# A change to a kernel

A Trainium2 kernel in raw Bass. Each change is traced through the code before it is run; then its result is given, and at the end why.

## The inputs

From the reference program:

~~~python
kernel_name = 'mk_flamingo_gated_d2_seqx_r8_4375a6'
~~~

The reference program's inputs, by name, type and shape:

~~~text
x: float32 [16, 56, 128]
ctx_1024: float32 [16, 1500, 128]
mask_BxS2_bf0: bool [16, 1500]
g_xattn: float32 [2]
g_ffn: float32 [2]
L0_xattn_Wq: float32 [128, 1024]
L0_xattn_Wkv: float32 [128, 2048]
L0_xattn_Wout: float32 [1024, 128]
L0_xattn_bout: float32 [128]
L0_ffn_gate_w: float32 [8, 128]
L0_ffn_gate_b: float32 [8]
L0_ffn_w1: float32 [8, 128, 128]
L0_ffn_b1: float32 [8, 128]
L0_ffn_w2: float32 [8, 128, 128]
L0_ffn_b2: float32 [8, 128]
L0_ffn_w3: float32 [8, 128, 128]
L0_ffn_b3: float32 [8, 128]
L1_xattn_Wq: float32 [128, 128]
L1_xattn_bq: float32 [128]
L1_xattn_Wkv: float32 [128, 256]
L1_xattn_bkv: float32 [256]
L1_xattn_Wout: float32 [128, 128]
L1_xattn_bout: float32 [128]
L1_ffn_P_w: float32 [64, 128]
L1_ffn_U1: float32 [12, 64]
L1_ffn_U2: float32 [12, 64]
L1_ffn_U3: float32 [12, 64]
L1_ffn_W1: float32 [12, 128, 128]
L1_ffn_W2: float32 [12, 128, 128]
L1_ffn_b2: float32 [12, 128]
~~~

## The kernel

This version passes the check below. Parts that the changes do not touch are left out, as marked.

~~~python
from contextlib import ExitStack
import concourse.bass as bass
from concourse import mybir
F32 = mybir.dt.float32
F32R = mybir.dt.float32r
BF16 = mybir.dt.bfloat16
U8 = mybir.dt.uint8
ALU = mybir.AluOpType
ACT = mybir.ActivationFunctionType
AX = mybir.AxisListType.X
P = 128
B, SQ, SK, D = 16, 56, 1500, 128
TOK = B * SQ
NT = TOK // P
HALVES = ((0, 4), (4, 3))
H = 16
DH0 = 64
DH1 = D // H
EPS = 1e-5
BIG = 1e30
KPQ = -(-SK // SQ)
LASTQ = SK - (KPQ - 1) * SQ
QG = 8
NG = SQ // QG
GK = QG * KPQ
CK = GK // 2
UNITS = ((0, 2), (2, 2), (4, 2), (6, 1))
NU = len(UNITS)
SLOTS = 2
KT = 12
SKP = KT * P
HG = 4
GH = H // HG
GROWS = GH * DH1
MASK_ROW = 3 * GROWS
MAX_ROW = MASK_ROW + 1
QCOLS = GH * SQ
PAIRS = H // 2
PQ = 2 * SQ
KC = 3
VH = DH1 + 1
VW = 168
# ... lines 43 to 47 left out
def raw(ap):
    return ap.bitcast(F32)
def build(nc, a, out):
    ctx = ExitStack()
    with ctx:
        def sem(name):
            return ctx.enter_context(nc.semaphore(name))
        def sb(name, shape, dt=F32, scope=ctx):
            return scope.enter_context(nc.sbuf_tensor(name, shape, dt))
        bank = [ctx.enter_context(nc.psum_tensor(f"bank{i}", [P, 512], F32)) for i in range(4)]
        wide = [ctx.enter_context(nc.psum_tensor(f"wide{i}", [P, 2, 512], F32)) for i in range(2)]
        PS = [bank[0][:, :], bank[1][:, :], bank[2][:, :], bank[3][:, :],
# ... lines 60 to 72 left out
        ctxT = [sb(f"ctxT{s}", [P, SKP]) for s in range(SLOTS)]
        rows = sb("rows", [1, 2 * D + E0])
        wq1 = sb("wq1", [P, D])
        wk1 = sb("wk1", [P, D])
        wv1 = sb("wv1", [P, D])
# ... lines 78 to 84 stand in the diff
        one = ExitStack()
        qk = sb("qk", [P, TOK * H], scope=one)
        G = sb("G", [P, H, D], scope=one)
        M = sb("M", [P, H, D], scope=one)
# ... lines 89 to 110 left out
        acc0 = sb("acc0", [P, NT, D], scope=moe)
# ... lines 112 to 116 left out
        cwT = sb("cwT", [E0, TOK], scope=moe)
        moe.close()
        one.close()
        early = ExitStack()
        wq0 = sb("wq0", [DH0, H, D], scope=early)
# ... lines 122 to 142 stand in the diff
        four = ExitStack()
        f1 = sb("f1", [P, E1, D], scope=four)
        f2 = sb("f2", [P, E1, D], scope=four)
# ... lines 146 to 148 left out
        oT = sb("oT", [P, TOK], scope=four)
        den = sb("den", [H, TOK], scope=four)
        rden = sb("rden", [H, TOK], scope=four)
        xaT = sb("xaT", [PADDR, TOK], scope=four)
# ... lines 153 to 157 left out
        C = sb("C", [P, NT * 3, E1], scope=four)
# ... lines 159 to 168 left out
        small_loaded = sem("small_loaded")
        ffn0_loaded = sem("ffn0_loaded")
        ffn1_loaded = sem("ffn1_loaded")
        ctxT_loaded = [sem(f"ctxT_loaded{s}") for s in range(SLOTS)]
# ... lines 173 to 175 left out
        pool_done = sem("pool_done")
        const_done = sem("const_done")
# ... lines 178 to 192 left out
        x_new = sem("x_new")
        gate_done, gate_sub, gate_exp = sem("gate_done"), sem("gate_sub"), sem("gate_exp")
        cw_done, cwT_done, cwT_kept = sem("cw_done"), sem("cwT_done"), sem("cwT_kept")
        b3_done, b3_kept = sem("b3_done"), sem("b3_kept")
# ... lines 197 to 209 stand in the diff
        st_done, exp1_done = sem("st_done"), sem("exp1_done")
        pv_done, pv_bank_free = sem("pv_done"), sem("pv_bank_free")
        oT_loaded, oT_done = sem("oT_loaded"), sem("oT_done")
# ... lines 213 to 218 left out
        hg_done, hT_done, hT_kept = sem("hg_done"), sem("hT_done"), sem("hT_kept")
        out_done = sem("out_done")
# ... lines 221 to 228 stand in the diff
            sp.dma_start(x[:, :, :], a["x"]).then_inc(x_loaded, 16)
# ... lines 230 to 242 stand in the diff
            with sp.Fori(0, B // SLOTS - 1) as i:
                for s in range(SLOTS):
                    b = i * SLOTS + s
                    sp.wait_ge(s0_done, (b + 1) * NU)
                    sp.dma_start(ctxT[s][:, :], a["ctxT"][bass.ds(b + SLOTS, 1)].rearrange("o p n -> (o p) n")).then_inc(ctxT_loaded[s], 16)
                    sp.wait_ge(ac_done, (b + 1) * NU)
                    sp.dma_start(ctxn[s][:, :, :], a["ctxn"][bass.ds(b + SLOTS, 1)].rearrange("o p c d -> (o p) c d")).then_inc(ctxn_loaded[s], 16)
# ... lines 250 to 309 stand in the diff
            sp.wait_ge(pv_bank_free, B + 1)
            for h in range(H):
                g, hh = h // 3, h % 3
                row = 32 * (g % 4) + hh * VH
                col = 168 * (g // 4) + hh * SQ
                dst = oT[h * DH1:(h + 1) * DH1, :].rearrange("p (b q) -> p b q", b=B)
                ddn = den[h:h + 1, :].rearrange("p (b q) -> p b q", b=B)
                sp.dma_start(dst, pv[row:row + DH1, :, col:col + SQ]).then_inc(oT_loaded, 16)
                sp.dma_start(ddn, pv[row + DH1:row + VH, :, col:col + SQ]).then_inc(oT_loaded, 16)
            for n, (t0, nt) in enumerate(HALVES):
                sp.wait_ge(x_new, 3 * 2 + n + 1)
                sp.dma_start(out[:, t0:t0 + nt, :], x[:, t0:t0 + nt, :]).then_inc(out_done, 16)
            sp.wait_ge(out_done, 32)
        @block.gpsimd
        def _(pool):
            nc.gpsimd.memset(qstack[:, :, :, :, :].bitcast(F32), 0.0).then_inc(pool_done, 1)
            pool.wait_ge(pool_done, 1)
            nc.gpsimd.memset(qstack[MASK_ROW:MASK_ROW + 1, :, :, :, :].bitcast(F32), 1.0).then_inc(pool_done, 1)
            pool.wait_ge(pool_done, 2)
# ... lines 329 to 332 left out
            pool.wait_ge(qk_kept[0], H)
            pool.wait_ge(qk_kept[1], H)
            for s in range(SLOTS):
                nc.gpsimd.tensor_copy(qslot[s][:, :], qk[:, s * SQ * H:(s + 1) * SQ * H]).then_inc(qslot_done, 1)
            with pool.Fori(0, B // SLOTS - 1) as i:
                for s in range(SLOTS):
# ... lines 339 to 344 stand in the diff
                pe.wait_ge(xn_done, n + 1)
                for j, (t0, nt) in enumerate(HALVES):
                    for t in range(nt):
                        mm = pe.transpose(PS[4 + j][:, t * P:(t + 1) * P], xn[:, t0 + t, :], ident[:, :])
                    mm.then_inc(xnT_done, 1)
            def add_row(psum, row, n, stop=True):
                return pe.matmul(psum, ones_row[:, :], row, start=False, stop=stop)
            pe.wait_ge(w0_loaded, 64)
            for j in range(4):
                if j >= 2:
                    pe.wait_ge(g_kept, j - 1)
                for h in range(4):
                    mm = pe.matmul(PS[j % 2][:, h * D:(h + 1) * D], wq0[:, 4 * j + h, :], wk0[:, 4 * j + h, :], start=True, stop=True)
                mm.then_inc(g_done, 1)
            for j in range(4):
                if j >= 2:
                    pe.wait_ge(m_kept, j - 1)
                for h in range(4):
                    mm = pe.matmul(PS[2 + j % 2][:, h * D:(h + 1) * D], wv0[:, 4 * j + h, :], wo0[:, 4 * j + h, :], start=True, stop=True)
                mm.then_inc(m_done, 1)
# ... lines 365 to 374 left out
            def scores0(n, u, s):
                first, cnt = UNITS[u]
                for g in range(cnt):
# ... lines 378 to 380 left out
                    dst = PS[n % 2][:, g * 256:g * 256 + GK]
                    keys = ctxT[s][:, 0:KPQ * SQ].rearrange("p (t i) -> p i t", i=SQ)[:, i0:i0 + QG, :]
                    pe.matmul(dst, qslot[s][:, i0 * H:(i0 + QG) * H], keys, start=True, stop=False)
                    mm = pe.matmul(dst, pick[:, :], blockm[:, kind, :], start=False, stop=True)
                mm.then_inc(s0_done, 1)
            def transposes0(u, par):
                first, cnt = UNITS[u]
                for g in range(cnt):
                    for c in range(2):
                        mm = pe.transpose(PS[2 + par][0:CK, (2 * g + c) * P:(2 * g + c + 1) * P],
                                          p0[par][:, g, c * CK:(c + 1) * CK], ident[:, :])
                mm.then_inc(p0T_done, 1)
            def values0(u, par, s):
                first, cnt = UNITS[u]
                for g in range(cnt):
                    for c in range(2):
                        mm = pe.matmul(PS[4 + 2 * par][:, g * P:(g + 1) * P], ctxn[s][:, 2 * (first + g) + c, :],
# ... lines 398 to 433 left out
            def project_out(n, weight_of, lhs_of, count, row):
                for j, (t0, nt) in enumerate(HALVES):
                    for t in range(nt):
                        dst = PS[j][:, t * P:(t + 1) * P]
                        for h in range(count):
                            pe.matmul(dst, lhs_of(t0 + t, h), weight_of(h), start=(h == 0), stop=False)
                        mm = add_row(dst, row, D)
# ... lines 441 to 447 left out
            for t in range(NT):
                pe.matmul(PS[6][:, t * E0:(t + 1) * E0], xT[:, t * P:(t + 1) * P], gwT[:, :], start=True, stop=False)
                mm = add_row(PS[6][:, t * E0:(t + 1) * E0], rows[:, 2 * D:2 * D + E0], E0)
            mm.then_inc(gate_done, 1)
# ... lines 452 to 464 left out
            def layer3(s):
                t0, w = width(s)
                pe.wait_ge(l2_kept, s + 1)
                if s >= 2:
                    pe.wait_ge(l3_kept, s - 1)
# ... lines 470 to 475 stand in the diff
            layer1(1)
            layer2(0)
            pe.wait_ge(cw_done, 1)
            for j, (t0, nt) in enumerate(HALVES):
                for t in range(nt):
                    mm = pe.transpose(PS[6 + j][0:E0, t * P:(t + 1) * P], cw[:, t0 + t, :], ident[:, :])
                mm.then_inc(cwT_done, 1)
            pe.wait_ge(cwT_kept, 2)
            for j, (t0, nt) in enumerate(HALVES):
                for t in range(nt):
                    mm = pe.matmul(PS[6 + j][:, t * P:(t + 1) * P], cwT[:, (t0 + t) * P:(t0 + t + 1) * P], b3[:, :], start=True, stop=True)
                mm.then_inc(b3_done, 1)
            for s in range(NS):
                if s + 2 < NS:
                    layer1(s + 2)
# ... lines 491 to 522 stand in the diff
                for g in range(HG):
                    mm = pe.matmul(wide[t % 2][:, g // 2, (g % 2) * QCOLS:(g % 2 + 1) * QCOLS],
                                   kstack[s][:, g, t * P:(t + 1) * P], qs[s][:, g, :, :], start=True, stop=True)
                mm.then_inc(st_done, 1)
            def values1(s, t):
                for g in range(PG):
                    heads = 3 if g < 5 else 1
                    pcols = p1[t % 3][:, :, :].rearrange("p a c -> p (a c)")[:, 3 * g * SQ:(3 * g + heads) * SQ]
                    mm = pe.matmul(PVB[32 * (g % 4):32 * (g % 4) + 32, 168 * (g // 4):168 * (g // 4) + heads * SQ],
# ... lines 532 to 561 stand in the diff
                            if t + 2 == KT:
                                pe.wait_ge(c_loaded[1 - s], 64 * (i + s + 1))
                            scores1(1 - s, t + 2 - KT)
                        if t == 0:
# ... lines 566 to 583 stand in the diff
            pe.wait_ge(rden_done, 1)
            for j in range(2):
                pe.matmul(PS[2 + j][:, 0:448], spread[:, :], rden[:, j * 448:(j + 1) * 448], start=True, stop=True).then_inc(spread_done, 1)
            pe.wait_ge(oT_done, 1)
            project_out(1, lambda h: wo1[:, :], lambda t, h: oT[:, t * P:(t + 1) * P], 1, rows[:, D:2 * D])
# ... lines 589 to 594 left out
            for t in range(NT):
                mm = pe.matmul(PS[2][:, t * 3 * E1:(t + 1) * 3 * E1], xaT[:, t * P:(t + 1) * P], uT[:, :], start=True, stop=True)
            mm.then_inc(z_done, 1)
# ... lines 598 to 605 left out
            pe.wait_ge(x_new, 6)
            mixture(0, xT, f1)
            pe.wait_ge(C_done, 1)
            for j, (t0, nt) in enumerate(HALVES):
                for t in range(nt):
                    mm = pe.transpose(PS[j][0:E1, t * P:(t + 1) * P], C[:, 3 * (t0 + t) + 2, :], ident[:, :])
                mm.then_inc(c3T_done, 1)
            pe.wait_ge(c3T_kept, 2)
            for j, (t0, nt) in enumerate(HALVES):
                for t in range(nt):
                    mm = pe.matmul(PS[j][:, t * P:(t + 1) * P], c3T[:, (t0 + t) * P:(t0 + t + 1) * P], fb2[:, :], start=True, stop=True)
                mm.then_inc(fb_done, 1)
            pe.wait_ge(hg_done, 1)
            for j, (t0, nt) in enumerate(HALVES):
                for t in range(nt):
                    mm = pe.transpose(PS[2 + j][:, t * P:(t + 1) * P], hg[:, t0 + t, :], ident[:, :])
                mm.then_inc(hT_done, 1)
# ... lines 623 to 625 left out
        def _(act):
            def norm_parts(n):
                act.wait_ge(var_done, n + 1)
                nc.scalar.activation(sd[:, :], mv[:, :, 1], ACT.Sqrt, bias=eps[:, 0:1]).then_inc(sd_done, 1)
                act.wait_ge(xnT_done, 2 * n + 2)
                nc.scalar.copy(xT[:, 512:TOK], PS[5][:, 0:TOK - 512]).then_inc(xT_done, 1)
            for j in range(4):
# ... lines 633 to 641 stand in the diff
            def exp0(u, par, n):
                first, cnt = UNITS[u]
                act.wait_ge(max0_done, n + 1)
                for g in range(cnt):
                    ins = nc.scalar.activation(p0[par][:, g, :], PS[par][:, g * 256:g * 256 + GK], ACT.Exp,
                                               bias=nmax0[:, par, g:g + 1], accum_out=psum0[:, par, g:g + 1])
                ins.then_inc(exp0_done, 1)
            def body0(i, last):
                for k in range(SLOTS * NU):
                    n = i * (SLOTS * NU) + k
                    if not (last and k + 2 >= SLOTS * NU):
# ... lines 653 to 657 left out
                    nc.scalar.copy(qk[:, bass.ds(start, cnt * P)], PS[4 + 2 * (k % 2)][:, 0:cnt * P]).then_inc(ac_kept, 1)
# ... lines 659 to 666 left out
            def relu1(s):
# ... lines 668 to 671 left out
                nc.scalar.activation(h1[s % 2][:, 0:w], PS[s % 2][:, 0:w], ACT.Relu, bias=b12[:, 0, s // 2:s // 2 + 1]).then_inc(l1_kept, 1)
            def relu2(s):
                w = HALVES[s % 2][1] * P
                act.wait_ge(l2_done, s + 1)
# ... lines 676 to 681 stand in the diff
            relu2(0)
            for s in range(NS):
                if s + 2 < NS:
# ... lines 685 to 702 stand in the diff
                    for t in range(KT):
# ... lines 704 to 710 stand in the diff
            norm_parts(3)
            for j in range(2):
# ... lines 713 to 716 left out
            for j, (t0, nt) in enumerate(HALVES):
                act.wait_ge(c3T_done, j + 1)
                nc.scalar.copy(c3T[:, t0 * P:(t0 + nt) * P], PS[j][0:E1, 0:nt * P]).then_inc(c3T_kept, 1)
            for j, (t0, nt) in enumerate(HALVES):
                act.wait_ge(fb_done, j + 1)
                nc.scalar.copy(y2[:, t0:t0 + nt, :].rearrange("p t d -> p (t d)"), PS[j][:, 0:nt * P]).then_inc(fb_kept, 1)
            act.wait_ge(mix_kept, NT * 3)
            nc.scalar.activation(hg[:, :, :], y1[:, :, :], ACT.Gelu).then_inc(hg_done, 1)
            for j, (t0, nt) in enumerate(HALVES):
                act.wait_ge(hT_done, j + 1)
                nc.scalar.copy(hT[:, t0 * P:(t0 + nt) * P], PS[2 + j][:, 0:nt * P]).then_inc(hT_kept, 1)
        @block.vector
        def _(dve):
            steps = [0]
            def link(ins):
                steps[0] += 1
                ins.then_inc(v_step, 1)
                dve.wait_ge(v_step, steps[0])
            def layernorm(n):
# ... lines 736 to 742 left out
                link(nc.vector.reciprocal(rstd[:, :], sd[:, :]))
                for t in range(NT):
                    ins = nc.vector.tensor_scalar(xn[:, t, :], x[:, t, :], mv[:, t, 0:1], rstd[:, t:t + 1], ALU.subtract, ALU.mult)
# ... lines 746 to 750 left out
                return ap.unsqueeze(2).to_broadcast([P, ap.shape[1], n])
            link(nc.vector.memset(eps[:, :], EPS))
# ... lines 753 to 766 stand in the diff
            def max0(u, par, n):
                cnt = UNITS[u][1]
                dve.wait_ge(s0_done, n + 1)
                nc.vector.tensor_reduce(nmax0[:, par, 0:cnt], PS[par].rearrange("p (g k) -> p g k", g=2)[:, 0:cnt, 0:GK],
                                        AX, ALU.max, negate=True).then_inc(max0_done, 1)
            def norm0(u, par, n):
# ... lines 773 to 776 left out
                for g in range(cnt):
                    ins = nc.vector.tensor_scalar(p0[par][:, g, :], p0[par][:, g, :], rsum0[:, par, g:g + 1], None, ALU.mult)
# ... lines 779 to 782 left out
                nc.vector.tensor_copy(p0T[par][:, 0:cnt, :, :].rearrange("p g c q -> p (g c q)"),
                                      PS[2 + par][0:CK, 0:cnt * 256]).then_inc(p0T_kept, 1)
# ... lines 785 to 795 stand in the diff
            with dve.Fori(0, B // SLOTS - 1) as i:
                body0(i, False)
            body0(B // SLOTS - 1, True)
            def residual(src_of, n, gate):
                for j, (t0, nt) in enumerate(HALVES):
                    ins = nc.vector.scalar_tensor_tensor(out=x[:, t0:t0 + nt, :].rearrange("p t d -> p (t d)"),
                                                         in0=src_of(j, t0, nt), scalar=tg[:, gate:gate + 1],
                                                         in1=x[:, t0:t0 + nt, :].rearrange("p t d -> p (t d)"),
                                                         op0=ALU.mult, op1=ALU.add)
                    ins.then_inc(x_new, 1)
                dve.wait_ge(x_new, 2 * n + 2)
# ... lines 807 to 814 left out
            nc.vector.tensor_tensor(probs[:, :, :], logits, bc(top0[:, :], E0), ALU.subtract).then_inc(gate_sub, 1)
# ... lines 816 to 829 left out
            link(nc.vector.tensor_tensor(cw[:, :, :], pick0[:, :, :], probs[:, :, 0:1].to_broadcast([P, NT, E0]), ALU.mult))
            link(nc.vector.scalar_tensor_tensor(out=left[:, :, :], in0=pick0[:, :, :], scalar=-2.0, in1=left[:, :, :], op0=ALU.mult, op1=ALU.add))
            first_largest(left[:, :, :], pick0[:, :, :], top0[:, :], E0, order0)
            link(nc.vector.tensor_tensor(pick0[:, :, :], pick0[:, :, :], probs[:, :, 1:2].to_broadcast([P, NT, E0]), ALU.mult))
            nc.vector.tensor_tensor(cw[:, :, :], cw[:, :, :], pick0[:, :, :], ALU.add).then_inc(cw_done, 1)
            for j, (t0, nt) in enumerate(HALVES):
                dve.wait_ge(cwT_done, j + 1)
# ... lines 837 to 843 stand in the diff
                if s >= 2:
                    dve.wait_ge(l3_kept, s - 1)
                for t in range(nt):
                    ins = nc.vector.scalar_tensor_tensor(out=acc0[:, t0 + t, :], in0=PS[4 + s % 2][:, t * P:(t + 1) * P],
# ... lines 848 to 878 stand in the diff
                nc.vector.tensor_reduce(mx3[:, pair, c:c + 1], (PS[1], PS[2])[m % 2][0:PQ, :], AX, ALU.max).then_inc(m1_kept, 1)
            def turn_max(b):
                dve.wait_ge(m1_kept, (b + 1) * NM)
                nc.vector.tensor_reduce(negm[0:PQ, 0:PAIRS].bitcast(F32R), mx3[:, :, :], AX, ALU.max, negate=True).then_inc(negm_done, 1)
                dve.wait_ge(negm_done, b + 1)
                nc.vector.transpose(negmT[:, :], negm[:, :]).then_inc(negmT_done, 1)
            def keep_pv(b):
                dve.wait_ge(pv_done, (b + 1) * KT)
# ... lines 887 to 918 stand in the diff
            dve.wait_ge(oT_loaded, 16 * H * 2)
            nc.vector.reciprocal(rden[:, :], den[:, :]).then_inc(rden_done, 1)
            for j in range(2):
                dve.wait_ge(spread_done, j + 1)
                half = oT[:, j * 448:(j + 1) * 448]
                link(nc.vector.tensor_tensor(half, half, PS[2 + j][:, 0:448], ALU.mult))
            nc.vector.tensor_scalar(oT[:, :], oT[:, :], bcol[:, 2:3], None, ALU.add).then_inc(oT_done, 1)
            dve.wait_ge(o_done, 4)
            residual(lambda j, t0, nt: PS[j][:, 0:nt * P], 2, 2)
# ... lines 928 to 932 left out
            nc.vector.tensor_tensor(zl[:, :, :], z[:, :, :], bc(top2[:, :], E1), ALU.subtract).then_inc(zsub_done, 1)
# ... lines 934 to 945 left out
            nc.vector.tensor_tensor(C[:, :, :], C[:, :, :], bc(top1[:, :], E1), ALU.mult).then_inc(C_done, 1)
            dve.wait_ge(C_done, 1)
            def mix(which, dst):
                for n in range(NT * 3):
# ... lines 950 to 952 left out
                    for e in range(4):
                        first = which == 0 and e4 == 0 and e == 0
                        coef = C[:, 3 * t + which, 4 * e4 + e:4 * e4 + e + 1]
                        src = PS[4 + m % 4][:, e * D:(e + 1) * D]
                        if first:
                            ins = nc.vector.tensor_scalar(dst[:, t, :], src, coef, None, ALU.mult)
                        else:
                            ins = nc.vector.scalar_tensor_tensor(out=dst[:, t, :], in0=src, scalar=coef, in1=dst[:, t, :], op0=ALU.mult, op1=ALU.add)
# ... lines 961 to 974 left out
    ctxT = np.zeros((B, P, SKP), ctx.dtype)
# ... lines 976 to 1030 left out
~~~

## The check

Each version is built for the chip and then run in the instruction-level simulator with its race detector on. The run must end, and the outputs must be finite and agree with the reference within bounds. A version can fail by a data race, a semaphore race, a deadlock, NaN or inf, wrong values, a read of memory that it has not written, or a refusal by the build. The simulator fills memory that was never written with NaN and refuses most reads of bytes that still belong to an earlier tile.

## Change 1, to the kernel above

~~~diff
--- before.py
+++ after.py
@@ -78,7 +78,6 @@
         wo1 = sb("wo1", [P, D])
         spread = sb("spread", [H, P])
         bcol = sb("bcol", [P, 3])
-        mask8 = sb("mask8", [B, SK], U8)
         qstack = sb("qstack", [P, B, HG, GH, SQ], F32R)
         order_0 = sb("order_0", [P, NT, E0])
         order_1 = sb("order_1", [P, NT * 3, E1])
@@ -122,21 +121,21 @@
         wk0 = sb("wk0", [DH0, H, D], scope=early)
         wv0 = sb("wv0", [DH0, H, D], scope=early)
         wo0 = sb("wo0", [DH0, H, D], scope=early)
+        mask8 = sb("mask8", [B, SK], U8, scope=early)
+        maskr = sb("maskr", [B, SKP], F32R, scope=early)
         early.close()
         two = ExitStack()
         kstack = [sb(f"kstack{s}", [P, HG, SKP], F32R, scope=two) for s in range(SLOTS)]
+        k12 = sb("k12", [P, 2, SKP], F32R, scope=two)
+        V = [sb(f"V{s}", [P, KT, VW], scope=two) for s in range(SLOTS)]
         qs = [sb(f"qs{s}", [P, HG, GH, SQ], F32R, scope=two) for s in range(SLOTS)]
-        maskr = sb("maskr", [B, SKP], F32R, scope=two)
-        k1 = sb("k1", [P, SKP], F32R, scope=two)
-        k2 = sb("k2", [P, SKP], F32R, scope=two)
-        V = [sb(f"V{s}", [P, KT, VW], scope=two) for s in range(SLOTS)]
+        qm = [sb(f"qm{s}", [P, HG, GH, SQ], F32R, scope=two) for s in range(SLOTS)]
         p1 = [sb(f"p1_{s}", [P, 2, 2 * QCOLS], scope=two) for s in range(3)]
         mx3 = sb("mx3", [PQ, PAIRS, KC], scope=two)
         negm = sb("negm", [P, 32], scope=two)
         negmT = sb("negmT", [P, 32], scope=two)
         three = ExitStack()
-        q1 = sb("q1", [P, TOK], F32R, scope=three)
-        q2 = sb("q2", [P, TOK], F32R, scope=three)
+        q12 = sb("q12", [P, 2, TOK], F32R, scope=three)
         three.close()
         pv = sb("pv", [P, B, 336], scope=two)
         two.close()
@@ -197,13 +196,16 @@
         l1_done, l1_kept = sem("l1_done"), sem("l1_kept")
         l2_done, l2_kept = sem("l2_done"), sem("l2_kept")
         l3_done, l3_kept = sem("l3_done"), sem("l3_kept")
+        k12_stored, q12_stored = sem("k12_stored"), sem("q12_stored")
         q_done, q1_kept, q2_kept = sem("q_done"), sem("q1_kept"), sem("q2_kept")
         qstack_done = sem("qstack_done")
-        maskr_done, mask_stored = sem("maskr_done"), sem("mask_stored")
+        mask_loaded, maskr_done, mask_stored = sem("mask_loaded"), sem("maskr_done"), sem("mask_stored")
         k_done, k1_kept, k2_kept = sem("k_done"), sem("k1_kept"), sem("k2_kept")
         v_done, v_kept = sem("v_done"), sem("v_kept")
         kst_loaded = [[sem(f"kst_loaded{s}_{c}") for c in range(KC)] for s in range(SLOTS)]
         qs_loaded = [sem(f"qs_loaded{s}") for s in range(SLOTS)]
+        qm_loaded = [sem(f"qm_loaded{s}") for s in range(SLOTS)]
+        kones_done, vones_done = sem("kones_done"), sem("vones_done")
         m1_done, m1_kept = sem("m1_done"), sem("m1_kept")
         negm_done, negmT_done = sem("negm_done"), sem("negmT_done")
         c_loaded = [sem(f"c_loaded{s}") for s in range(SLOTS)]
@@ -221,8 +223,10 @@
         NUNITS = B * NU
         NTILES = B * KT
         NM = PAIRS * KC
-        KDMA = 13
+        KDMA = 4
         mask_rows = nc.dram_tensor("mask_rows", (B, SKP), F32).ap()
+        k12_rows = nc.dram_tensor("k12_rows", (B, P, 2, SKP), F32).ap()
+        q12_rows = nc.dram_tensor("q12_rows", (P, 2, TOK), F32).ap()
         block = ctx.enter_context(nc.Block())
         @block.sync
         def _(sp):
@@ -230,13 +234,16 @@
             sp.dma_start(ident[:, :], a["ident"]).then_inc(x_loaded, 16)
             for name, t in (("wq0", wq0), ("wk0", wk0), ("wv0", wv0), ("wo0", wo0)):
                 sp.dma_start(t[:, :, :], a[name]).then_inc(w0_loaded, 16)
+            sp.dma_start(mask8[:, :], a["mask"]).then_inc(mask_loaded, 16)
             for s in range(SLOTS):
                 sp.dma_start(ctxT[s][:, :], a["ctxT"][s]).then_inc(ctxT_loaded[s], 16)
                 sp.dma_start(ctxn[s][:, :, :], a["ctxn"][s]).then_inc(ctxn_loaded[s], 16)
             for name, t in (("pick", pick_f[:, :]), ("block", block_f[:, :, :]), ("rows", rows[:, :]),
                             ("gates", gates[:, :]), ("wq1", wq1[:, :]), ("wk1", wk1[:, :]), ("wv1", wv1[:, :]),
-                            ("wo1", wo1[:, :]), ("bcol", bcol[:, :]), ("spread", spread[:, :]), ("mask", mask8[:, :])):
+                            ("wo1", wo1[:, :]), ("bcol", bcol[:, :]), ("spread", spread[:, :])):
                 sp.dma_start(t, a[name]).then_inc(small_loaded, 16)
+            sp.wait_ge(maskr_done, 1)
+            sp.dma_start(mask_rows, raw(maskr[:, :])).then_inc(mask_stored, 16)
             for name, t in (("w1", w1[:, :, :]), ("w2", w2[:, :, :]), ("w3", w3[:, :, :]), ("gwT", gwT[:, :]),
                             ("b12", b12[:, :, :]), ("b3", b3[:, :])):
                 sp.dma_start(t, a[name]).then_inc(ffn0_loaded, 16)
@@ -250,60 +257,70 @@
             for s in range(SLOTS):
                 sp.wait_ge(s0_done, (B - SLOTS + s + 1) * NU)
                 sp.dma_start(ctxT[s][:, :], a["ctxT"][s]).then_inc(ctxT_loaded[s], 16)
-            sp.wait_ge(pool_done, 2)
-            sp.wait_ge(q1_kept, 2)
-            sp.wait_ge(q2_kept, 2)
-            for part, src in enumerate((q1, q2, q1)):
-                for g in range(HG):
-                    for hh in range(GH):
-                        row = part * GROWS + hh * DH1
-                        frm = g * GROWS + hh * DH1
-                        sp.dma_start(raw(qstack[row:row + DH1, :, g, hh, :]),
-                                     raw(src[frm:frm + DH1, :].rearrange("p (b q) -> p b q", b=B))).then_inc(qstack_done, 16)
-            sp.wait_ge(qstack_done, 16 * 3 * HG * GH)
-            sp.wait_ge(maskr_done, 1)
-            sp.dma_start(mask_rows, raw(maskr[:, :])).then_inc(mask_stored, 16)
-            sp.wait_ge(mask_stored, 16)
-            sp.wait_ge(const_done, 4)
-            def load_queries(b, s):
-                sp.dma_start(raw(qs[s][:, :, :, :]), raw(qstack[:, bass.ds(b, 1), :, :, :]).rearrange("p o g h q -> p (o g) h q")).then_inc(qs_loaded[s], 16)
             def stack_keys(b, s, c):
                 cols = slice(c * 512, (c + 1) * 512)
                 sp.dma_start(raw(kstack[s][MASK_ROW:MASK_ROW + 1, :, cols]),
                              mask_rows[bass.ds(b, 1), cols].unsqueeze(1).to_broadcast([1, HG, 512])).then_inc(kst_loaded[s][c], 16)
-                sp.wait_ge(k2_kept, b * KC + c + 1)
-                for part, src in enumerate((k1, k1, k2)):
-                    for g in range(HG):
-                        sp.dma_start(raw(kstack[s][part * GROWS:(part + 1) * GROWS, g, cols]),
-                                     raw(src[g * GROWS:(g + 1) * GROWS, cols])).then_inc(kst_loaded[s][c], 16)
-            def load_max(b, s):
+                sp.wait_ge(k12_stored, (b * KC + c + 1) * 16)
+                for part, src in enumerate((0, 0, 1)):
+                    sp.dma_start(raw(kstack[s][part * GROWS:(part + 1) * GROWS, :, cols]),
+                                 k12_rows[bass.ds(b, 1), :, src, cols].rearrange("o (g r) n -> r (o g) n", r=GROWS)).then_inc(kst_loaded[s][c], 16)
+            def load_queries(dst, b, signal):
+                sp.dma_start(raw(dst[:, :, :, :]), raw(qstack[:, bass.ds(b, 1), :, :, :]).rearrange("p o g h q -> p (o g) h q")).then_inc(signal, 16)
+            def load_max(b, s, n):
                 sp.wait_ge(negmT_done, b + 1)
+                sp.wait_ge(qs_loaded[s], 16 * (n + 1))
+                dst = qs[s][MAX_ROW:MAX_ROW + 1, :, :, :].rearrange("o g (k h) q -> o (g k) (h q)", k=2)
                 for r in range(4):
                     n = min(32, PQ - 32 * r)
-                    dst = qs[s][MAX_ROW:MAX_ROW + 1, :, :, :].rearrange("o g (k h) q -> o (g k) (h q)", k=2)
                     sp.dma_start(raw(dst[:, :, 32 * r:32 * r + n]), negmT[32 * r:32 * r + PAIRS, 0:n]).then_inc(c_loaded[s], 16)
+            sp.wait_ge(mask_stored, 16)
             for s in range(SLOTS):
-                load_queries(s, s)
+                sp.wait_ge(kones_done, s + 1)
                 for c in range(KC):
                     stack_keys(s, s, c)
-            load_max(0, 0)
-            def sample(b, s, last):
+            sp.wait_ge(v_done, KC)
+            sp.dma_start(ctxT[0][:, :], a["ctxT"][SLOTS]).then_inc(ctxT_loaded[0], 16)
+            sp.wait_ge(pool_done, 2)
+            sp.wait_ge(q1_kept, 2)
+            sp.wait_ge(q2_kept, 2)
+            sp.dma_start(q12_rows, raw(q12[:, :, :])).then_inc(q12_stored, 16)
+            sp.wait_ge(q12_stored, 16)
+            for part, src in enumerate((0, 1, 0)):
+                for hh in range(GH):
+                    row = part * GROWS + hh * DH1
+                    for g in range(HG):
+                        frm = g * GROWS + hh * DH1
+                        sp.dma_start(raw(qstack[row:row + DH1, :, g, hh, :]),
+                                     q12_rows[frm:frm + DH1, src, :].rearrange("p (b q) -> p b q", b=B)).then_inc(qstack_done, 16)
+            sp.wait_ge(qstack_done, 16 * 3 * HG * GH)
+            for s in range(SLOTS):
+                load_queries(qm[s], s, qm_loaded[s])
+                load_queries(qs[s], s, qs_loaded[s])
+            load_max(0, 0, 0)
+            def sample(i, s, last):
+                b = i * SLOTS + s
                 if not last:
-                    sp.wait_ge(v_done, (b + 1) * KC)
-                    sp.dma_start(ctxT[s][:, :], a["ctxT"][bass.ds(b + SLOTS, 1)].rearrange("o p n -> (o p) n")).then_inc(ctxT_loaded[s], 16)
+                    sp.wait_ge(m1_done, (b + 1) * NM)
+                    load_queries(qm[s], b + SLOTS, qm_loaded[s])
+                if not (last or (s == 1 and type(b) is int)):
+                    sp.wait_ge(v_done, (b + 2) * KC)
+                    sp.dma_start(ctxT[1 - s][:, :], a["ctxT"][bass.ds(b + 3, 1)].rearrange("o p n -> (o p) n")).then_inc(ctxT_loaded[1 - s], 16)
                 for c in range(KC):
                     if c == KC - 1 and not (last and s == 1):
-                        load_max(b + 1, 1 - s)
+                        load_max(b + 1, 1 - s, i + s)
                     if not last:
                         sp.wait_ge(st_done, b * KT + 4 * (c + 1))
                         stack_keys(b + SLOTS, s, c)
                 if not last:
-                    load_queries(b + SLOTS, s)
-            with sp.Fori(0, B // SLOTS - 1) as i:
+                    load_queries(qs[s], b + SLOTS, qs_loaded[s])
+            with sp.Fori(0, B // SLOTS - 2) as i:
                 for s in range(SLOTS):
-                    sample(i * SLOTS + s, s, False)
+                    sample(i, s, False)
             for s in range(SLOTS):
-                sample(B - SLOTS + s, s, True)
+                sample(B // SLOTS - 2, s, False)
+            for s in range(SLOTS):
+                sample(B // SLOTS - 1, s, True)
             sp.wait_ge(st_done, NTILES - KT)
             for name, t in (("f1", f1[:, :, :]), ("f2", f2[:, :, :]), ("pwT", pwT[:, :]), ("uT", uT[:, :]), ("fb2", fb2[:, :])):
                 sp.dma_start(t, a[name]).then_inc(ffn1_loaded, 16)
@@ -339,6 +356,25 @@
                     b = i * SLOTS + s
                     pool.wait_ge(s0_done, (b + 1) * NU)
                     nc.gpsimd.tensor_copy(qslot[s][:, :], qk[:, bass.ds((b + SLOTS) * (SQ * H), SQ * H)]).then_inc(qslot_done, 1)
+            def store_keys(b, c):
+                cols = slice(c * 512, (c + 1) * 512)
+                pool.wait_ge(k2_kept, b * KC + c + 1)
+                pool.dma_start(k12_rows[bass.ds(b, 1), :, :, cols].rearrange("o p k n -> (o p) k n"),
+                               raw(k12[:, :, cols])).then_inc(k12_stored, 16)
+            pool.wait_ge(x_new, 2)
+            for s in range(SLOTS):
+                nc.gpsimd.memset(kstack[s][MASK_ROW:P, :, :].bitcast(F32), 1.0).then_inc(kones_done, 1)
+                pool.wait_ge(kones_done, s + 1)
+                nc.gpsimd.memset(V[s][:, :, 0:H * VH].rearrange("p t (h e) -> p t h e", e=VH)[:, :, :, DH1:VH], 1.0).then_inc(vones_done, 1)
+                pool.wait_ge(vones_done, 2 * s + 1)
+                nc.gpsimd.memset(V[s][:, :, H * VH:VW], 1.0).then_inc(vones_done, 1)
+                pool.wait_ge(vones_done, 2 * s + 2)
+            for b in range(SLOTS):
+                for c in range(KC):
+                    store_keys(b, c)
+            with pool.Fori(0, B - SLOTS) as i:
+                for c in range(KC):
+                    store_keys(i + SLOTS, c)
         @block.tensor
         def _(pe):
             def transpose_x(n):
@@ -470,6 +506,21 @@
                 for t in range(w // P):
                     mm = pe.matmul(PS[4 + s % 2][:, t * P:(t + 1) * P], h2[s % 2][:, t * P:(t + 1) * P], w3[:, s // 2, :], start=True, stop=True)
                 mm.then_inc(l3_done, 1)
+            def keys(b, s, c, psum):
+                if c == 0:
+                    if not (type(b) is int and b == 0):
+                        pe.wait_ge(v_kept, b * KC)
+                else:
+                    pe.wait_ge(k2_kept, b * KC + c)
+                pe.matmul(psum, wk1[:, :], ctxT[s][:, c * 512:(c + 1) * 512], start=True, stop=True).then_inc(k_done, 1)
+            def values(b, s, c, psum):
+                if c == 0:
+                    pe.wait_ge(k2_kept, (b + 1) * KC)
+                else:
+                    pe.wait_ge(v_kept, b * KC + c)
+                for t in range(4):
+                    mm = pe.matmul(psum[:, t * P:(t + 1) * P], ctxT[s][:, (4 * c + t) * P:(4 * c + t + 1) * P], wv1[:, :], start=True, stop=True)
+                mm.then_inc(v_done, 1)
             NS = 2 * E0
             pe.wait_ge(x_new, 2)
             layer1(0)
@@ -491,32 +542,27 @@
                 if s + 1 < NS:
                     layer2(s + 1)
                 layer3(s)
+                if s == 0:
+                    pe.wait_ge(b3_kept, 2)
+                    for b in range(SLOTS):
+                        pe.wait_ge(ctxT_loaded[b], 16 * (B // SLOTS + 1))
+                if 1 <= s <= SLOTS * 2 * KC:
+                    b, piece = divmod(s - 1, 2 * KC)
+                    (keys if piece < KC else values)(b, b, piece % KC, PS[7])
             transpose_x(2)
             pe.wait_ge(xT_done, 6)
             for j in range(2):
                 pe.matmul(PS[j][:, 0:448], wq1[:, :], xT[:, j * 448:(j + 1) * 448], start=True, stop=True).then_inc(q_done, 1)
-            KV, MB, PVB = PS[0], (PS[1], PS[2]), PS[3]
-            def keys(b, s, c):
-                if c == 0:
-                    pe.wait_ge(v_kept, b * KC)
-                else:
-                    pe.wait_ge(k2_kept, b * KC + c)
-                pe.matmul(KV, wk1[:, :], ctxT[s][:, c * 512:(c + 1) * 512], start=True, stop=True).then_inc(k_done, 1)
-            def values(b, s, c):
-                if c == 0:
-                    pe.wait_ge(k2_kept, (b + 1) * KC)
-                else:
-                    pe.wait_ge(v_kept, b * KC + c)
-                for t in range(4):
-                    mm = pe.matmul(KV[:, t * P:(t + 1) * P], ctxT[s][:, (4 * c + t) * P:(4 * c + t + 1) * P], wv1[:, :], start=True, stop=True)
-                mm.then_inc(v_done, 1)
+            MB, PVB = (PS[1], PS[2]), PS[3]
             def maximum(b, s, n, m):
                 c, pair = divmod(m, PAIRS)
+                if m == 0:
+                    pe.wait_ge(qm_loaded[s], 16 * (n + 1))
                 if pair == 0:
                     pe.wait_ge(kst_loaded[s][c], 16 * KDMA * (n + 1))
                 if not (type(b) is int and b == 0 and m < 2):
                     pe.wait_ge(m1_kept, b * NM + (m - 1))
-                q = qs[s][0:MAX_ROW, pair // 2, 2 * (pair % 2):2 * (pair % 2) + 2, :]
+                q = qm[s][0:MAX_ROW, pair // 2, 2 * (pair % 2):2 * (pair % 2) + 2, :]
                 pe.matmul(MB[m % 2][0:PQ, :], q, kstack[s][0:MAX_ROW, pair // 2, c * 512:(c + 1) * 512],
                           start=True, stop=True).then_inc(m1_done, 1)
             def scores1(s, t):
@@ -532,30 +578,20 @@
                                    V[s][:, t, 3 * VH * g:3 * VH * g + 32], pcols,
                                    start=(t == 0 and g < 4), stop=(t == KT - 1), skip_group_check=True)
                 mm.then_inc(pv_done, 1)
-            for s in range(SLOTS):
-                pe.wait_ge(ctxT_loaded[s], 16 * (B // SLOTS + 1))
-                if s == 0:
-                    pe.wait_ge(q1_kept, 2)
-                    pe.wait_ge(q2_kept, 2)
-                for c in range(KC):
-                    keys(s, s, c)
-                for c in range(KC):
-                    values(s, s, c)
-            pe.wait_ge(qs_loaded[0], 16)
             for m in range(NM):
                 maximum(0, 0, 0, m)
-            pe.wait_ge(const_done, 4)
+            for m in range(PAIRS):
+                maximum(1, 1, 0, m)
+            pe.wait_ge(v_kept, SLOTS * KC)
             pe.wait_ge(c_loaded[0], 64)
             scores1(0, 0)
             scores1(0, 1)
             def body1(i, last):
                 for s in range(SLOTS):
                     b = i * SLOTS + s
+                    final = last and s == 1
                     for t in range(KT):
-                        tile = b * KT + t
-                        nb = b + 1
-                        final = last and s == 1
-                        pe.wait_ge(exp1_done, tile + 1)
+                        pe.wait_ge(exp1_done, b * KT + t + 1)
                         if t + 2 < KT:
                             scores1(s, t + 2)
                         elif not final:
@@ -566,18 +602,18 @@
                             pe.wait_ge(v_kept, (b + 1) * KC)
                             pe.wait_ge(pv_bank_free, b + 1)
                         values1(s, t)
-                        if not final and t < 8:
-                            if t == 0:
-                                pe.wait_ge(qs_loaded[1 - s], 16 * (i + s + 1))
-                            for m in range(3 * t, 3 * t + 3):
-                                maximum(nb, 1 - s, i + s, m)
+                        for m in (2 * t, 2 * t + 1):
+                            if t < KT - 4 and not final:
+                                maximum(b + 1, 1 - s, i + s, PAIRS + m)
+                            if t >= KT - 4 and not last:
+                                maximum(b + SLOTS, s, i + 1, m - 2 * (KT - 4))
                         if not last:
                             if t == 0:
                                 pe.wait_ge(ctxT_loaded[s], 16 * (B // SLOTS + 2) + 16 * i)
                             if t in (1, 3, 5):
-                                keys(b + SLOTS, s, (t - 1) // 2)
+                                keys(b + SLOTS, s, (t - 1) // 2, PS[0])
                             if t in (7, 9, 11):
-                                values(b + SLOTS, s, (t - 7) // 2)
+                                values(b + SLOTS, s, (t - 7) // 2, PS[0])
             with pe.Fori(0, B // SLOTS - 1) as i:
                 body1(i, False)
             body1(B // SLOTS - 1, True)
@@ -633,9 +669,10 @@
                 act.wait_ge(g_done, j + 1)
                 nc.scalar.mul(G[:, 4 * j:4 * j + 4, :].rearrange("p h d -> p (h d)"), PS[j % 2], DH0 ** -0.5).then_inc(g_kept, 1)
             norm_parts(0)
-            act.wait_ge(small_loaded, 176)
+            act.wait_ge(small_loaded, 160)
             nc.scalar.activation(tg[:, :], gates[:, :], ACT.Tanh).then_inc(a_step, 1)
             qk_t = qk[:, :].rearrange("p (t h) -> p h t", h=H)
+            act.wait_ge(mask_stored, 16)
             for h in range(H):
                 act.wait_ge(qk_done, 2 * h + 1)
                 nc.scalar.copy(qk_t[:, h, 0:448], PS[2 * h % 4][:, 0:448]).then_inc(qk_kept[0], 1)
@@ -676,6 +713,11 @@
                 if s >= 2:
                     act.wait_ge(l3_done, s - 1)
                 nc.scalar.activation(h2[s % 2][:, 0:w], PS[2 + s % 2][:, 0:w], ACT.Relu, bias=b12[:, 1, s // 2:s // 2 + 1]).then_inc(l2_kept, 1)
+            def keep_k1(b, c, psum):
+                act.wait_ge(k_done, b * KC + c + 1)
+                if not (type(b) is int and b == 0):
+                    act.wait_ge(k12_stored, ((b - 1) * KC + c + 1) * 16)
+                nc.scalar.activation(k12[:, 0, c * 512:(c + 1) * 512], psum, ACT.Identity, bias=bcol[:, 1:2]).then_inc(k1_kept, 1)
             NS = 2 * E0
             relu1(0)
             relu1(1)
@@ -685,18 +727,12 @@
                     relu1(s + 2)
                 if s + 1 < NS:
                     relu2(s + 1)
+                if 1 <= s <= SLOTS * 2 * KC and (s - 1) % (2 * KC) < KC:
+                    keep_k1((s - 1) // (2 * KC), (s - 1) % (2 * KC), PS[7])
             norm_parts(2)
             for j in range(2):
                 act.wait_ge(q_done, j + 1)
-                nc.scalar.activation(q1[:, j * 448:(j + 1) * 448], PS[j][:, 0:448], ACT.Identity, bias=bcol[:, 0:1]).then_inc(q1_kept, 1)
-            def keep_k1(b, n, s, c):
-                act.wait_ge(k_done, b * KC + c + 1)
-                if not (type(b) is int and b == 0):
-                    act.wait_ge(kst_loaded[1 - s][c], 16 * KDMA * (n + 1))
-                nc.scalar.activation(k1[:, c * 512:(c + 1) * 512], PS[0], ACT.Identity, bias=bcol[:, 1:2]).then_inc(k1_kept, 1)
-            for s in range(SLOTS):
-                for c in range(KC):
-                    keep_k1(s, 0, s, c)
+                nc.scalar.activation(q12[:, 0, j * 448:(j + 1) * 448], PS[j][:, 0:448], ACT.Identity, bias=bcol[:, 0:1]).then_inc(q1_kept, 1)
             def body1(i, last):
                 for s in range(SLOTS):
                     b = i * SLOTS + s
@@ -704,7 +740,7 @@
                         act.wait_ge(st_done, b * KT + t + 1)
                         nc.scalar.activation(p1[t % 3][:, :, :], wide[t % 2][:, :, 0:2 * QCOLS], ACT.Exp, scale=SCALE1).then_inc(exp1_done, 1)
                         if not last and t in (1, 3, 5):
-                            keep_k1(b + SLOTS, i + s, s, (t - 1) // 2)
+                            keep_k1(b + SLOTS, (t - 1) // 2, PS[0])
             with act.Fori(0, B // SLOTS - 1) as i:
                 body1(i, False)
             body1(B // SLOTS - 1, True)
@@ -753,14 +789,18 @@
             nc.vector.memset(ones_row[:, :], 1.0)
             dve.wait_ge(x_loaded, 32)
             layernorm(0)
+            dve.wait_ge(mask_loaded, 16)
+            nc.vector.memset(maskr[:, SK:SKP].bitcast(F32), -BIG)
+            nc.vector.tensor_scalar(maskr[:, 0:SK], mask8[:, :], -BIG, None, ALU.mult).then_inc(maskr_done, 1)
             for j in range(4):
                 dve.wait_ge(m_done, j + 1)
                 nc.vector.tensor_copy(M[:, 4 * j:4 * j + 4, :].rearrange("p h d -> p (h d)"), PS[2 + j % 2]).then_inc(m_kept, 1)
             keep_xT(0)
-            dve.wait_ge(small_loaded, 176)
+            dve.wait_ge(small_loaded, 160)
             nc.vector.tensor_copy(pick[:, :], pick_f[:, :])
             nc.vector.tensor_copy(blockm[:, :, :], block_f[:, :, :]).then_inc(const_done, 1)
             qk_t = qk[:, :].rearrange("p (t h) -> p h t", h=H)
+            dve.wait_ge(mask_stored, 16)
             for h in range(H):
                 dve.wait_ge(qk_done, 2 * h + 2)
                 nc.vector.tensor_copy(qk_t[:, h, 448:TOK], PS[(2 * h + 1) % 4][:, 0:448]).then_inc(qk_kept[1], 1)
@@ -785,11 +825,11 @@
             def body0(i, last):
                 for k in range(SLOTS * NU):
                     n = i * (SLOTS * NU) + k
+                    if not (last and k + 2 >= SLOTS * NU):
+                        max0((k + 2) % NU, k % 2, n + 2)
                     if not (last and k + 1 >= SLOTS * NU):
                         norm0((k + 1) % NU, (k + 1) % 2, n + 1)
                     keep_p0T(k % NU, k % 2, n)
-                    if not (last and k + 2 >= SLOTS * NU):
-                        max0((k + 2) % NU, k % 2, n + 2)
             max0(0, 0, 0)
             max0(1, 1, 1)
             norm0(0, 0, 0)
@@ -837,7 +877,17 @@
                 nc.vector.tensor_copy(cwT[:, t0 * P:(t0 + nt) * P], PS[6 + j][0:E0, 0:nt * P]).then_inc(cwT_kept, 1)
             for j, (t0, nt) in enumerate(HALVES):
                 dve.wait_ge(b3_done, j + 1)
-                link(nc.vector.tensor_copy(acc0[:, t0:t0 + nt, :].rearrange("p t d -> p (t d)"), PS[6 + j][:, 0:nt * P]))
+                nc.vector.tensor_copy(acc0[:, t0:t0 + nt, :].rearrange("p t d -> p (t d)"), PS[6 + j][:, 0:nt * P]).then_inc(b3_kept, 1)
+            dve.wait_ge(b3_kept, 2)
+            def keep_k2(b, c, psum):
+                dve.wait_ge(k1_kept, b * KC + c + 1)
+                cols = slice(c * 512, (c + 1) * 512)
+                nc.vector.scalar_tensor_tensor(out=k12[:, 1, cols], in0=psum, scalar=bcol[:, 1:2], in1=k12[:, 0, cols].bitcast(F32),
+                                               op0=ALU.add, op1=ALU.subtract).then_inc(k2_kept, 1)
+            def keep_v(b, s, c, psum):
+                dve.wait_ge(v_done, b * KC + c + 1)
+                nc.vector.tensor_copy(V[s][:, 4 * c:4 * c + 4, 0:H * VH].rearrange("p t (h e) -> p t h e", e=VH)[:, :, :, 0:DH1],
+                                      psum.rearrange("p (t h e) -> p t h e", t=4, e=DH1)).then_inc(v_kept, 1)
             for s in range(2 * E0):
                 t0, nt = HALVES[s % 2]
                 dve.wait_ge(l3_done, s + 1)
@@ -848,31 +898,24 @@
                                                          scalar=cw[:, t0 + t, s // 2:s // 2 + 1], in1=acc0[:, t0 + t, :],
                                                          op0=ALU.mult, op1=ALU.add)
                 ins.then_inc(l3_kept, 1)
+                if 1 <= s <= SLOTS * 2 * KC:
+                    b, piece = divmod(s - 1, 2 * KC)
+                    if piece == KC:
+                        dve.wait_ge(vones_done, 2 * b + 2)
+                    if piece < KC:
+                        keep_k2(b, piece, PS[7])
+                    else:
+                        keep_v(b, b, piece - KC, PS[7])
             dve.wait_ge(l3_kept, 2 * E0)
             residual(lambda j, t0, nt: acc0[:, t0:t0 + nt, :].rearrange("p t d -> p (t d)"), 1, 1)
             layernorm(2)
-            nc.vector.memset(maskr[:, SK:SKP].bitcast(F32), -BIG)
-            nc.vector.tensor_scalar(maskr[:, 0:SK], mask8[:, :], -BIG, None, ALU.mult).then_inc(maskr_done, 1)
-            for s in range(SLOTS):
-                link(nc.vector.memset(kstack[s][MASK_ROW:P, :, :].bitcast(F32), 0.0))
-                nc.vector.memset(kstack[s][MASK_ROW:MASK_ROW + 2, :, :].bitcast(F32), 1.0).then_inc(const_done, 1)
-                link(nc.vector.memset(V[s][:, :, :], 1.0))
+            nc.vector.memset(negm[:, :], 0.0).then_inc(const_done, 1)
             nc.vector.memset(negmT[:, :], 0.0).then_inc(pv_bank_free, 1)
-            nc.vector.memset(negm[:, :], 0.0).then_inc(const_done, 1)
             keep_xT(2)
             for j in range(2):
                 dve.wait_ge(q1_kept, j + 1)
-                nc.vector.scalar_tensor_tensor(out=q2[:, j * 448:(j + 1) * 448], in0=PS[j][:, 0:448], scalar=bcol[:, 0:1],
-                                               in1=q1[:, j * 448:(j + 1) * 448].bitcast(F32), op0=ALU.add, op1=ALU.subtract).then_inc(q2_kept, 1)
-            def keep_k2(b, c):
-                dve.wait_ge(k1_kept, b * KC + c + 1)
-                cols = slice(c * 512, (c + 1) * 512)
-                nc.vector.scalar_tensor_tensor(out=k2[:, cols], in0=PS[0], scalar=bcol[:, 1:2], in1=k1[:, cols].bitcast(F32),
-                                               op0=ALU.add, op1=ALU.subtract).then_inc(k2_kept, 1)
-            def keep_v(b, s, c):
-                dve.wait_ge(v_done, b * KC + c + 1)
-                nc.vector.tensor_copy(V[s][:, 4 * c:4 * c + 4, 0:H * VH].rearrange("p t (h e) -> p t h e", e=VH)[:, :, :, 0:DH1],
-                                      PS[0].rearrange("p (t h e) -> p t h e", t=4, e=DH1)).then_inc(v_kept, 1)
+                nc.vector.scalar_tensor_tensor(out=q12[:, 1, j * 448:(j + 1) * 448], in0=PS[j][:, 0:448], scalar=bcol[:, 0:1],
+                                               in1=q12[:, 0, j * 448:(j + 1) * 448].bitcast(F32), op0=ALU.add, op1=ALU.subtract).then_inc(q2_kept, 1)
             def keep_max(b, m):
                 c, pair = divmod(m, PAIRS)
                 dve.wait_ge(m1_done, b * NM + m + 1)
@@ -887,32 +930,31 @@
                 nc.vector.tensor_copy(pv[:, bass.ds(b, 1), 0:168], PS[3][:, 0:168].unsqueeze(1))
                 nc.vector.tensor_copy(pv[0:32, bass.ds(b, 1), 168:336], PS[3][0:32, 168:336].unsqueeze(1))
                 nc.vector.tensor_copy(pv[32:64, bass.ds(b, 1), 168:168 + SQ], PS[3][32:64, 168:168 + SQ].unsqueeze(1)).then_inc(pv_bank_free, 1)
-            for s in range(SLOTS):
-                for c in range(KC):
-                    keep_k2(s, c)
-                for c in range(KC):
-                    keep_v(s, s, c)
             for m in range(NM):
                 keep_max(0, m)
             turn_max(0)
+            for m in range(PAIRS):
+                keep_max(1, m)
             def body1(i, last):
                 for s in range(SLOTS):
                     b = i * SLOTS + s
                     final = last and s == 1
                     for t in range(KT):
-                        if not final and t < 8:
-                            for m in range(3 * t, 3 * t + 3):
-                                keep_max(b + 1, m)
-                        if not final and t == 7:
+                        for m in (2 * t, 2 * t + 1):
+                            if t < KT - 4 and not final:
+                                keep_max(b + 1, PAIRS + m)
+                            if t >= KT - 4 and not last:
+                                keep_max(b + SLOTS, m - 2 * (KT - 4))
+                        if t == KT - 5 and not final:
                             turn_max(b + 1)
                         if not last:
                             if t in (1, 3, 5):
-                                keep_k2(b + SLOTS, (t - 1) // 2)
-                            if t in (9, 11):
-                                keep_v(b + SLOTS, s, (t - 9) // 2)
+                                keep_k2(b + SLOTS, (t - 1) // 2, PS[0])
+                            if t in (8, 10):
+                                keep_v(b + SLOTS, s, (t - 8) // 2, PS[0])
                     keep_pv(b)
                     if not last:
-                        keep_v(b + SLOTS, s, 2)
+                        keep_v(b + SLOTS, s, 2, PS[0])
             with dve.Fori(0, B // SLOTS - 1) as i:
                 body1(i, False)
             body1(B // SLOTS - 1, True)
~~~

### Trace

1. The diff, in order.
   - mask8 and maskr move into `early`. k1/k2 become k12, q1/q2 become q12, and qm is added. V and k12 move up, right after kstack.
   - New semaphores: k12_stored, q12_stored, mask_loaded, qm_loaded, kones_done, vones_done. KDMA goes from 13 to 4. DRAM scratch k12_rows and q12_rows is added.
   - SP: early mask path, key stacking from DRAM, new query and ctxT schedule. Pool: ones memsets and `store_keys`.
   - PE, ACT and DVE: keys and values of samples 0 and 1 move into the MoE loop on PS[7], and maxima run one chunk ahead. small_loaded goes 176 to 160. max0 moves before norm0.

2. Mask path. Does the `early` space clash with qk? wq0..wo0 take 4 x 8192 = 32768 bytes, mask8 1500 and maskr 6144, so about 40.4 KB under qk's 57344. The ACT and DVE qk copies now start with `wait_ge(mask_stored, 16)`. SP issues that store after maskr_done, which follows mask_loaded. The mask bytes are finished with before qk is written.

3. small_loaded: the list now holds 10 DMAs, and 10 x 16 = 160. Both printed waits agree.

4. Layout during MoE. kstack is 2 x 24576 = 49152, k12 brings it to 61440, V to 77568. qk, G and M of `one` end at 73728. The next 3840 bytes depend on lines 89 to 110, which are left out, so no finding rests on them. Writers of the known part come after x_new 2: Pool waits `x_new, 2`, and PE keys follow the same wait. The qk, G and M readers precede that residual. Total space: `two` gains 7168 - 6144 bytes and mask8's 1500 leave, so growth is nil.

5. Ones. Pool memsets kstack rows 96..127 to 1.0, where rows 98 and up were 0.0. Does that change scores? qstack is memset to 0.0 with only row 96 set to 1.0, and row 97 is filled in qs by load_max. Rows 98 and up multiply by zero, so the sum is unchanged. V's ones columns and its tail 144:168 are memset, and DVE waits `vones_done, 2 * b + 2` before its first copy there.

6. PS[7] in MoE. PE waits b3_kept 2 before keys(0), and layer3 uses PS[4] and PS[5]. At s = 1..3 keys, s = 4..6 values, s = 7..12 sample 1. keys c=1 waits k2_kept 1; values c=0 waits k2_kept 3; sample 1's keys c=0 waits v_kept 3. The DVE and ACT pieces sit at the same s. E0's value is left out; 12 pieces need 2*E0 >= 13. scores1 into wide1 comes after `v_kept, SLOTS * KC`.

7. ctxT counts. A slot has 1 + 7 + 1 = 9 loads before sample 2, and PE at body b=0 waits 16*10. SP issues sample 2 after v_done 3; sample(0,0) loads sample 3 into ctxT[1] after v_done 6; b=12 loads 15; b=13 with s=1 is skipped. This matches PE's waits through sample 15.

8. Maximum schedule. Prologue: sample 0 m 0..23, sample 1 m 0..7. Body b: t=0..7 gives m 8..23 of b+1, t=8..11 gives m 0..7 of b+2. DVE runs the same lists. The qm wait for b+2 is 16*(i+2), and that load is the slot's (i+2)th. kst waits use 4 DMAs (one mask, three parts), so 64 each. The mx3 column 0 overwrite at t=8 follows turn_max at t=7, which waits negm_done. No cycle appears: SP's load_max(b+1) needs turn_max at t=7, while PE's c_loaded wait is at t=10.

9. qs. load_max waits `qs_loaded[s], 16 * (n + 1)` before n is reused by the loop, so the MAX_ROW write follows the full load. The reload comes after st_done b*12+12.

10. negm: const_done 4 is no longer awaited. Does the transpose still see the memset? The later DVE q2_kept increment is awaited by SP, which leads through q12_stored, qstack_done and qm_loaded to PE's m1_done, awaited by keep_max. VectorE is strict FIFO, so the path remains.

11. body0: max0(n+2) now precedes norm0(n+1). It waits s0_done n+3. PE's order there lies in left-out lines, so nothing can be concluded.

12. k12_stored. Pool runs `pool.wait_ge(k2_kept, b * KC + c + 1)` and then a DMA with `.then_inc(k12_stored, 16)`. For b=0: DMA 0 after k2_kept 1, DMA 1 after k2_kept 2, DMA 2 after k2_kept 3. Does anything hold DMA 1 until DMA 0 has landed? k2_kept 2 needs k1_kept 2 and k_done 2, and PE's keys c=1 waits only k2_kept 1. ACT's k12_stored wait is skipped for b=0, and for b=1 it names sample 0's DMAs. Pool itself never waits on k12_stored. So nothing holds it.

13. Consequence. SP's `sp.wait_ge(k12_stored, (b * KC + c + 1) * 16)` asks for 16 at c=0 while DMAs 0 and 1 may both be in flight. The Trainium skill's DMA page says the engines finish independently, and a cumulative wait on a semaphore shared by two in-flight DMAs can pass before the first has landed. For example, 15 increments of DMA 0 and one of DMA 1 make 16. SP would then read k12_rows chunk 0 with a part missing.

14. Does it recur? In the steady loop keys come at t=1, 3, 5, again chained only through k2_kept. ACT's `((b - 1) * KC + c + 1) * 16` is partial likewise for c < 2. Contrast kst_loaded[s][c], qm_loaded[s] and ctxT_loaded[s]: each is separate per slot, or awaited at a full total. Only k12_stored is an open-ended shared count with several writers outstanding.

15. Weighing. Slots, counts, banks and the deadlock paths close on the printed lines. The one fault is k12_stored: its waits can be met by increments of different unordered DMAs, first at SP's wait for 16. The likely report is a semaphore race. The doubt is whether the detector treats one queue's DMAs as ordered.

Verdict before the run: it fails with a semaphore race (chance of passing: 36 in 100).

### Result

The version failed with a semaphore race.

~~~text
SemaphoreRace: SP (I-132) waits for semaphore $152 k12_stored >= 16, which can be met by Pool (I-617) (incremented it to 16) and also by Pool (I-619) (incremented it to 32): on hardware the wait may pass after either.
~~~

## Trying a fix

Steps 12 to 14 found this fault. In the message, Pool I-617 and I-619, which bring k12_stored to 16 and 32, are sample 0's first two `store_keys` DMAs; SP I-132 is the c=0 wait in `stack_keys`. A repair needs separate counts for the three chunks, at SP's and ACT's waits alike.

~~~diff
--- before.py
+++ after.py
@@ -197,5 +197,6 @@
         l2_done, l2_kept = sem("l2_done"), sem("l2_kept")
         l3_done, l3_kept = sem("l3_done"), sem("l3_kept")
-        k12_stored, q12_stored = sem("k12_stored"), sem("q12_stored")
+        k12_stored = [sem(f"k12_stored{c}") for c in range(KC)]
+        q12_stored = sem("q12_stored")
         q_done, q1_kept, q2_kept = sem("q_done"), sem("q1_kept"), sem("q2_kept")
         qstack_done = sem("qstack_done")
@@ -262,5 +263,5 @@
                 sp.dma_start(raw(kstack[s][MASK_ROW:MASK_ROW + 1, :, cols]),
                              mask_rows[bass.ds(b, 1), cols].unsqueeze(1).to_broadcast([1, HG, 512])).then_inc(kst_loaded[s][c], 16)
-                sp.wait_ge(k12_stored, (b * KC + c + 1) * 16)
+                sp.wait_ge(k12_stored[c], (b + 1) * 16)
                 for part, src in enumerate((0, 0, 1)):
                     sp.dma_start(raw(kstack[s][part * GROWS:(part + 1) * GROWS, :, cols]),
@@ -361,5 +362,5 @@
                 pool.wait_ge(k2_kept, b * KC + c + 1)
                 pool.dma_start(k12_rows[bass.ds(b, 1), :, :, cols].rearrange("o p k n -> (o p) k n"),
-                               raw(k12[:, :, cols])).then_inc(k12_stored, 16)
+                               raw(k12[:, :, cols])).then_inc(k12_stored[c], 16)
             pool.wait_ge(x_new, 2)
             for s in range(SLOTS):
@@ -717,5 +718,5 @@
                 act.wait_ge(k_done, b * KC + c + 1)
                 if not (type(b) is int and b == 0):
-                    act.wait_ge(k12_stored, ((b - 1) * KC + c + 1) * 16)
+                    act.wait_ge(k12_stored[c], b * 16)
                 nc.scalar.activation(k12[:, 0, c * 512:(c + 1) * 512], psum, ACT.Identity, bias=bcol[:, 1:2]).then_inc(k1_kept, 1)
             NS = 2 * E0
~~~

Each chunk's semaphore gains 16 per sample. The store of sample b + 1 follows its k2_kept, k1_kept and ACT's wait for the stores through sample b, so its increments come after those that SP counts. No new wait can close a cycle. Two more semaphores are needed. The larger risk is a fault that this race hid: the overlap of V with left-out tensors, or the earlier max0 in body0. Chance of passing: 80 in 100.

The patched version passed the check.

The run confirms that the race is gone and that the risks in the forecast, the overlap of V and the earlier `max0`, brought no failure; the patched version was not run on a chip. The patch cures the fault: each chunk's next store now follows the landing of its last one. It gives up no overlap between the stores of different chunks, and costs two semaphores. Separate counts are one repair and not the only one, as the try has it: a wait in Pool for each store's full count before the next store is issued would also order the increments, but would give up that overlap. No hunk was tested alone. The printed lines show no other place to mend.

## Why change 1 failed

The deciding rule is on the Trainium skill's DMA page: a DMA's engines finish independently, so a running count shared by DMAs in flight does not tell which has landed. Before the change no store stood between `k1`, `k2` and `kstack`: SP copied them after `k2_kept`, and ACT waited for `kst_loaded[1 - s][c]`, separate per slot and chunk, before rewriting `k1`.

A chip could be harmed: SP could copy unfinished `k12_rows` bytes into `kstack`.

The trace in hindsight. The forecast before the first run was right. Steps 12 and 13 decided it, and they hold: the wait that the message names is the one that step 13 picked out. Recounted: 10 x 16 = 160, 77568 - 73728 = 3840, nine `ctxT` loads per slot before sample 2, 64 per `kst_loaded` round, maxima 8..23 then 0..7. Step 14 is too narrow in naming only c < 2: at b=1, c=2 ACT waits for 48 while sample 1's stores of chunks 0 and 1 may already be issued, so they can help fill the count for sample 0's chunk 2. The patched version mends that wait too. Steps 4, 6 and 11 met left-out lines and rested nothing on them; the patched version passes with those parts unchanged, in the simulator. The result settles step 15's doubt: the detector does not treat these two Pool DMAs as ordered.

To carry over. When a change makes several DMAs share one completion semaphore and a consumer waits on a running count, check that every increment which the wait does not count is ordered after the wait, or after the increments that it does count. DMAs that one wait counts together may be in flight together. A wait on the compute that fills the source shows neither order, unless that compute itself follows a wait for the stores that are counted.
